# A change to a kernel

A Trainium2 kernel in raw Bass. Each change is traced through the code before it is run; then its result is given, and at the end why.

## The inputs

From the reference program:

~~~python
kernel_name = 'mk_early_fusion_d2_tok_img768_r4_f39c64'
~~~

The reference program's inputs, by name, type and shape:

~~~text
x: float32 [2, 3, 64, 64]
txt: float32 [2, 32, 192]
L0_tok_W0: float32 [64, 48]
L0_tok_b0: float32 [64]
L0_tok_W1: float32 [64, 192]
L0_tok_b1: float32 [64]
L0_tok_W2: float32 [64, 768]
L0_tok_b2: float32 [64]
L0_tok_Wf: float32 [192, 192]
L0_tok_bf: float32 [192]
L0_tok_idx0: int32 [4096]
L0_tok_idx1: int32 [1024]
L0_tok_idx2: int32 [256]
L0_attn_Wq: float32 [192, 192]
L0_attn_Wk: float32 [192, 192]
L0_attn_Wv: float32 [192, 192]
L0_attn_Wo: float32 [192, 192]
L0_ffn_Wg: float32 [3, 192]
L0_ffn_W1: float32 [3, 192, 768]
L0_ffn_b1: float32 [3, 768]
L0_ffn_W2: float32 [3, 768, 192]
L0_ffn_b2: float32 [3, 192]
L1_attn_W_qkv: float32 [192, 576]
L1_attn_b_qkv: float32 [576]
L1_attn_W_proj: float32 [192, 192]
L1_attn_b_proj: float32 [192]
L1_ffn_w1: float32 [192, 96]
L1_ffn_b1: float32 [96]
L1_ffn_w2: float32 [96, 8]
L1_ffn_b2: float32 [8]
L1_ffn_down_w: float32 [8, 192, 256]
L1_ffn_down_b: float32 [8, 256]
L1_ffn_up_w: float32 [8, 256, 192]
L1_ffn_gamma: float32 [192]
L1_ffn_beta: float32 [192]
~~~

## The kernel

This version passes the check below. Parts that the changes do not touch are left out, as marked.

~~~python
from contextlib import ExitStack
import concourse.bass as bass
from concourse import mybir
F32 = mybir.dt.float32
BF16 = mybir.dt.bfloat16
I32 = mybir.dt.int32
U32 = mybir.dt.uint32
ALU = mybir.AluOpType
ACT = mybir.ActivationFunctionType
AX = mybir.AxisListType
NB = 2
P = 128
IMG, TXT = 256, 32
T = IMG + TXT
TP = 3 * P
SIZES = (P, P, TXT)
D = 192
HF = D // 2
NH, HD = 12, 16
HPG = 4
NG = NH // HPG
VW = 32
F0 = 768
NF = F0 // P
E0 = 3
E1, D1 = 8, 256
G1 = 96
# ... lines 28 to 30 left out
CAUSAL = sum(KEYW)
TILES = 2 * NH + NG
SW = T + 2
# ... lines 34 to 120 left out
def experts1(b):
    out = norm(3, b) + [("gate1", b)]
    for e in range(0, E1, ZG):
# ... lines 124 to 208 left out
        elif name == "tile" and args[1] == PROBS and args[2] > 0:
            keys += [("pt", args[0], args[2] - 1)]
        elif name == "drain" and args[1] == GT:
            keys += [("pt", args[0], GT - 1)]
        elif name == "part":
            keys += [("s1", args[0], args[1] + k) for k in range(args[2])]
    return {key: (n % RING, n // RING) for n, key in enumerate(keys)}
def fusion_program(nc, a, out):
    USES = plan_banks()
    COUNTED = counted_by()
    ctx = ExitStack()
    with ctx:
        def sb(name, shape, dt=F32):
            return ctx.enter_context(nc.sbuf_tensor(name, shape, dt))
        sems = {}
        def sem(*name):
            if name not in sems:
                sems[name] = ctx.enter_context(nc.semaphore("_".join(map(str, name))))
            return sems[name]
        ident = sb("ident", [P, P])
        ones_row = sb("ones_row", [1, P])
        ones_col = sb("ones_col", [P, 1])
        mask = sb("mask", [P, CAUSAL])
        iota8 = sb("iota8", [P, E1])
        idx = sb("idx", [P, 42], I32)
# ... lines 234 to 241 stand in the diff
        b_v = sb("b_v", [P, D])
        b_o = sb("b_o", [P, D])
# ... lines 244 to 250 stand in the diff
        b_z = sb("b_z", [P, E1, 2])
        gamma = sb("gamma", [P, D])
        beta = sb("beta", [P, D])
        pool_sb = sb("score_store", [P, NB, TILES * SW])
        scores = pool_sb[:].rearrange("p b (t n) -> p b t n", t=TILES)
        used = [0, 0]
        def share(b, parts, *shape):
            n = 1
            for k in shape:
                n *= k
            at = used[b]
            used[b] += n
            assert used[b] <= TILES * SW
            letters = "abcd"[0:len(shape)]
            return pool_sb[0:parts, b, at:at + n].rearrange(
                f"p ({' '.join(letters)}) -> p {' '.join(letters)}", **dict(zip(letters, shape)))
        picks = sum(PICKS)
        rows = share(1, P, picks, 2 * P).bitcast(I32)
        near = share(1, P, picks, 2 * P)
        chosen = near
        low = share(1, P, 2 * GROUP).bitcast(I32)
        low_is = share(1, P, 2 * GROUP, LO)
        pixels = share(1, P, PIX, LO)
# ... lines 274 to 280 stand in the diff
        patch1 = share(0, P, 8, NB * 12)
        patch2 = share(0, P, 2, NB * 48)
        seq0 = share(0, P, 2, NB, 48)
        seq1 = share(0, P, NB, 96)
        seq2 = share(0, P, NB, 96)
        t0 = share(0, 48, 2, NB, P)
        t1 = share(0, 96, NB, 2, 64)
        t2 = share(0, 96, NB, 8, 16)
        o1 = share(0, 64, NB, 64)
        o2 = share(0, 16, NB, 64)
        y_a = share(0, P, 2, NB, P)
        y_b = share(0, 64, 2, NB, P)
        w_tok1 = share(0, 96, 2, 64)
        w_tok2 = share(0, 96, 8, 64)
        w_tok0 = share(0, 48, 64)
        b_f = share(0, P, D)
        wf_a = share(0, P, D)
        wf_b = share(0, 64, D)
        interp1 = share(0, 64, IMG)
# ... lines 300 to 306 stand in the diff
        moments = sb("moments", [P, NB, 3, 2])
        var = sb("var", [P, NB, 3])
        std = sb("std", [P, NB, 3])
# ... lines 310 to 316 stand in the diff
        own_rows = sb("own_rows", [P, HPG, TXT])
        vals = sb("vals", [P, NB, 3, NH, VW])
        y_sb = sb("y_sb", [P, 2, TP])
        den = sb("den", [P, 2, 3, HPG])
        rden = sb("rden", [P, 2, 3, HPG])
        att = sb("att", [P, NB, 3, D])
        attT = sb("attT", [HF, NB, 2, TP])
        lg0 = sb("lg0", [1, NB, 8])
        top0 = sb("top0", [1, NB, 8])
        arg0 = sb("arg0", [1, NB, 8], U32)
        neg0 = sb("neg0", [1, NB])
        exp0 = sb("exp0", [1, NB, E0])
        sum0 = sb("sum0", [1, NB])
        wt0 = sb("wt0", [1, NB])
        wcol0 = sb("wcol0", [P, NB])
        xmean = sb("xmean", [HF, NB, 2])
        smax = sb("smax", [P, NB, TILES])
        nbias = sb("nbias", [P, NB, TILES])
        thr = sb("thr", [P, NB, TILES])
        key_var = sb("key_var", [P, NG, HPG])
        squares = zT[:, 0:NG, 0, :]
        last_squares = zT[:, 0:NG, 1, 0:P]
        bracket = sb("bracket", [P, NB, 3, 2, TILES])
        side = sb("side", [P, 2, TILES])
        diff = sb("diff", [P, NB, 2, 2, TILES])
        factor = sb("factor", [P, 3])
# ... lines 343 to 353 left out
        ps = sb("ps", [P, PR, TP])
        sq = sb("sq", [P, SQR, CAUSAL])
        psT = sb("psT", [P, PTR, TP])
        gT = sb("gT", [G1, NB, TP])
        lg1 = sb("lg1", [P, NB, 3, E1])
        max1 = sb("max1", [P, NB, 3])
        e1 = sb("e1", [P, NB, 3, E1])
# ... lines 361 to 364 left out
        hit = sb("hit", [P, NB, 2, 3, E1])
        w1 = sb("w1", [P, NB, 3, E1])
# ... lines 367 to 374 left out
        def filled(eng, *key):
            k, n = USES[key]
            eng.wait_ge(bank_full[k], n + 1)
            return banks[:, k, :]
        def emptied(eng, *key):
            k, n = USES[key]
            eng.wait_ge(bank_free[k], n + 1)
        def free_of(*key):
            return bank_free[USES[key][0]]
        def parts_done(n):
            return n // GT * len(parts_of_group()) + part_of(n % GT) + 1
        def outputs_made(eng, n):
            b, e = divmod(n, E1)
            if b == 0:
                eng.wait_ge(sem("out1_ready"), 2 * (e + 1))
            else:
                filled(eng, "up1", b, e, 1)
        block = ctx.enter_context(nc.Block())
        row_parts = ((0, 2), (2, HALFWAY), (HALFWAY, picks))
        LOADS = [
            ("idx", [(idx, "idx")]),
            ("rows0", [(mid, "mid"), (rows[:, 0:2], a["rows"][:, 0:2])]),
            ("pixels", [(iota_lo[:, 0, :], "iota_lo"), (pixels, "pixels")]),
            ("rows1", [(rows[:, 2:HALFWAY], a["rows"][:, 2:HALFWAY])]),
            ("rows2", [(rows[:, HALFWAY:picks], a["rows"][:, HALFWAY:picks])]),
# ... lines 400 to 410 stand in the diff
        def loaded(eng, group):
            eng.wait_ge(sem("loaded", group), N_LOADS[group])
        @block.sync
        def _(sp):
            for group, items in LOADS:
                for dst, name in items:
                    sp.dma_start(dst[:], a[name] if isinstance(name, str) else name).then_inc(sem("loaded", group), 16)
                if group == "pixels":
                    sp.wait_ge(sem("resid_zero"), 1)
                    for b in range(NB):
                        sp.dma_start(resid[0:TXT, b, 2, :], a["txt"][b]).then_inc(sem("text_in"), 16)
            for b in range(NB):
                sp.wait_ge(sem("expert_known", b), 1)
                e = sp.value_load(arg0[0:1, b, 0:1], min_val=0, max_val=E0 - 1)
                one = bass.ds(e, 1)
# ... lines 426 to 432 stand in the diff
                if b:
                    filled(sp, "down0", b - 1, 1)
# ... lines 435 to 442 stand in the diff
                sp.dma_start(out[b, 0:IMG, :].rearrange("(c p) d -> p c d", p=P), fin[:, b, 0:2, :]).then_inc(sem("stored"), 16)
                sp.dma_start(out[b, IMG:T, :], fin[0:TXT, b, 2, :]).then_inc(sem("stored"), 16)
            sp.wait_ge(sem("stored"), 64)
        @block.gpsimd
        def _(pool):
            pool.memset(resid[:, :, 2, :], 0.0).then_inc(sem("resid_zero"), 1)
            pool.memset(ident[:], 0.0).then_inc(sem("ident"), 1)
            pool.wait_ge(sem("ident"), 1)
            pool.affine_select(out=ident[:], in_=ident[:], compare_op=ALU.not_equal, fill=1.0, base=0,
                               pattern=[[-1, P]], channel_multiplier=1).then_inc(sem("ident"), 1)
            loaded(pool, "idx")
            def gather(dst, src, col, done):
                pool.indirect_dma_start(out=dst, out_offset=None, in_=src,
                                        in_offset=bass.IndirectOffsetOnAxis(ap=idx[:, col:col + 1], axis=0)).then_inc(done, 16)
            for k in range(8):
                gather(patch1[:, k, :], a["x1"], 32 + k, sem("patch1_in"))
            for k in range(2):
                gather(patch2[:, k, :], a["x2"], 40 + k, sem("patch2_in"))
            for gh in range(2):
                for s in range(2 * PICKS[gh], GROUP):
                    gather(patch0[:, gh, s, :], a["x0"], 16 * gh + s, sem("patch0_in", gh))
            pool_steps = [0]
            def step(ins):
                pool_steps[0] += 1
                ins.then_inc(sem("pool_step"), 1)
# ... lines 468 to 475 left out
            def first_guess(i):
# ... lines 477 to 479 left out
                mean = scores[:, b, cs, T]
# ... lines 481 to 514 left out
            def spread_last(b):
                loaded(pool, "att1")
# ... lines 517 to 541 left out
            def sub(i, t):
# ... lines 543 to 545 left out
                pool.tensor_tensor(w, scores[:, i // NG, (i % NG) * GT + t, 0:T], w, ALU.subtract).then_inc(sem("pool_subs"), 1)
            def add_to_residual(row, i, b):
                pool.wait_ge(sem("xhat_ready", i, b), 3)
                r = resid[:, b, :, :]
                pool.tensor_tensor(r, r, row[:].unsqueeze(1).to_broadcast([P, 3, D]), ALU.add).then_inc(sem("resid_plus", i, b), 1)
            for name, *args in ORDER:
# ... lines 552 to 558 left out
                elif name == "gate1":
                    b, = args
                    loaded(pool, "ffn1")
# ... lines 562 to 567 left out
                    deviations(*args)
                elif name == "leave":
                    i, k = args
                    if k == 0:
                        first_guess(i)
                    elif k in ACT_COUNTS:
                        draw_in(i, k - 1)
                elif name == "finish":
                    deviation(4, *args)
        @block.scalar
        def _(act):
            def out_of(ins, *key):
                ins.then_inc(free_of(*key), 1)
            def image():
                act.wait_ge(sem("ones_set"), 1)
                for n, (start, stop) in enumerate(row_parts):
                    loaded(act, f"rows{n}")
                    act.activation(near[:, start:stop], rows[:, start:stop], ACT.Square, bias=mid[:]).then_inc(sem("near_ready"), 1)
                p = filled(act, "o2")
                out_of(act.activation(o2.rearrange("p b n -> p (b n)"), p[0:16, 0:NB * 64], ACT.Copy), "o2")
                for gh in range(2):
                    pt = filled(act, "t0", gh)
                    out_of(act.activation(t0[:, gh, :, :].rearrange("p b n -> p (b n)"), pt[0:48, 0:NB * P], ACT.Copy), "t0", gh)
                    for b in range(NB):
                        py = filled(act, "y", gh, b)
                        act.activation(y_a[:, gh, b, :], py[:, 0:P], ACT.Identity, bias=b_tok01[:, 0:1]).then_inc(sem("y_a_ready"), 1)
# ... lines 594 to 600 stand in the diff
                p = filled(act, "qk", i, b, j)
                if i == 0:
                    ins = act.activation(keys[:, b, j - NG, 0:T], p[:, 0:T], ACT.Copy)
                else:
                    act.wait_ge(sem("b_q_ready"), 1)
                    ins = act.activation(queries[:, b, j, :], p[:, 0:T], ACT.Identity, scale=0.25 * TINY, bias=b_q[:, j:j + 1])
                out_of(ins, "qk", i, b, j)
            def square(b, h):
                n = b * NH + h
                p = filled(act, "s0", b, h)
                if n >= SQR:
                    act.wait_ge(sem("sq_used"), (n - SQR) // HPG + 1)
                out_of(act.activation(sq[:, n % SQR, :], p[:, 0:CAUSAL], ACT.Square, scale=0.25, bias=ones_col[:, 0:1]), "s0", b, h)
            def expert_weight(b):
                act.wait_ge(sem("expert_known", b), 1)
                act.activation(exp0[:, b, :], lg0[:, b, 0:E0], ACT.Exp, bias=neg0[:, b:b + 1],
                               accum_out=sum0[:, b:b + 1]).then_inc(sem("sum0_ready", b), 1)
            def hidden0(b, f):
                if f == 0:
                    act.wait_ge(sem("up_bias_in", b), 16)
                    if b:
                        filled(act, "down0", b - 1, 1)
                p = filled(act, "up0", b, f)
                out_of(act.activation(hid0[:, f, :], p[:, 0:T], ACT.Gelu, bias=b_up0[:, b, f:f + 1]), "up0", b, f)
            def exp_tile(i, t):
# ... lines 626 to 629 left out
                act.activation(es[:, n % PR, :], scores[:, b, at, 0:T], ACT.Exp, scale=1.0 / TINY,
                               bias=nbias[:, b, at:at + 1]).then_inc(sem("es_ready"), 1)
            def turn_tile(i, t):
# ... lines 633 to 636 left out
                out_of(act.activation(psT[:, n % PTR, :], p[:, 0:TP], ACT.Copy), "pt", i, t)
            def y_copy(i, b, g):
# ... lines 639 to 645 left out
                act.activation(y_sb[:, i, 0:T], y_bank[i], ACT.Copy).then_inc(sem("y_copied", i), 1)
            signs_made = [0]
            def sign_tile(i, t):
# ... lines 649 to 651 left out
                act.activation(signs[:, n % 2, :], scores[:, b, at, 0:T], ACT.Sign, scale=-1.0, bias=bracket[:, b, 0, 0, at:at + 1],
                               accum_out=bracket[:, b, 0, 1, at:at + 1]).then_inc(sem("act_counted"), 1)
                signs_made[0] += 1
            def gate1(b):
                p = filled(act, "gate1", b)
                out_of(act.activation(gT[:, b, 0:T], p[0:G1, 0:T], ACT.Gelu, bias=b_g1[:, 0:1]), "gate1", b)
# ... lines 658 to 660 left out
            def hidden1(b, e):
                n = b * E1 + e
                for c in range(2):
# ... lines 664 to 666 left out
                    out_of(act.activation(zT[:, n % ZG, c, :], p[:, 0:T], ACT.Gelu, bias=b_z[:, e, c:c + 1]), "z", b, e, c)
            for name, *args in ORDER:
                if name == "image":
                    image()
                elif name == "turn":
                    half_out(xT, "turn", *args)
# ... lines 673 to 711 left out
        def _(pe):
# ... lines 713 to 728 left out
            def image():
# ... lines 730 to 742 left out
                loaded(pe, "tok")
# ... lines 744 to 765 left out
                pe.wait_ge(sem("seq0_ready"), gh + 1)
                p = bank("t0", gh)
                for b in range(NB):
                    mm = pe.transpose(p[0:48, b * P:(b + 1) * P], seq0[:, gh, b, :], ident[:])
                full(mm, "t0", gh)
            def levels(gh):
                half = slice(gh * P, gh * P + P)
                emptied(pe, "t0", gh)
                for b in range(NB):
                    p = bank("y", gh, b)
                    pe.matmul(p[0:64, 0:P], w_tok0[:], t0[:, gh, b, :], start=True, stop=True)
                    pe.matmul(p[64:128, 0:P], o1[:, b, :], interp1[:, half], start=True, stop=True)
                    full(pe.matmul(p[0:64, P:2 * P], o2[:, b, :], interp2[:, half], start=True, stop=True), "y", gh, b)
            def fuse(gh):
                for b in range(NB):
                    p = bank("h", gh, b)
                    emptied(pe, "y", gh, b)
                    pe.matmul(p[:, 0:D], y_a[:, gh, b, :], wf_a[:], start=True, stop=False)
                    full(pe.matmul(p[:, 0:D], y_b[:, gh, b, :], wf_b[:], start=False, stop=True), "h", gh, b)
            def turn(src, name, i, b):
                for kc in range(2):
                    p = bank(name, i, b, kc)
                    for c in range(3):
                        mm = pe.transpose(p[0:HF, c * P:(c + 1) * P], src[:, b, c, kc * HF:(kc + 1) * HF], ident[:])
                    full(mm, name, i, b, kc)
            def turned(i, b):
# ... lines 792 to 797 stand in the diff
                        n = SIZES[c]
                        mm = pe.matmul(p[0:HF, kc:kc + 1], xhat[0:n, b, c, kc * HF:(kc + 1) * HF], ones_col[0:n, :],
                                       start=(c == 0), stop=(c == 2))
                full(mm, "token_sum", i, b)
            def qk_step(i, b, j):
                loaded(pe, f"att{i}")
                turned(2 * i, b)
                p = bank("qk", i, b, j)
                for kc in range(2):
                    mm = pe.matmul(p[:, 0:T], w_qk[i][:, kc, j, :], xT[:, b, kc, 0:T], start=(kc == 0), stop=(kc == 1))
                full(mm, "qk", i, b, j)
            def tokens_by(name, i, b, srcT, weights):
                for part in range(2):
                    p = bank(name, i, b, part)
                    for c in ((0, 1), (2,))[part]:
                        m = SIZES[c]
                        at = D * (c % 2)
                        for kc in range(2):
# ... lines 816 to 821 stand in the diff
                tokens_by("proj", i, b, attT, w_o)
            def scores0(b, g):
                if g == 0:
                    pe.wait_ge(sem("pads_set"), 1)
                    for j in range(2 * NG):
                        emptied(pe, "qk", 0, b, j)
                heads = [(hh, bank("s0", b, g * HPG + hh)) for hh in range(HPG)]
                for c in range(3):
                    for hh, p in heads:
                        r = 32 * hh
                        mm = pe.matmul(p[:, KEYAT[c]:KEYAT[c] + KEYW[c]], keys[r:r + 32, b, g, c * P:(c + 1) * P],
                                       queries[r:r + 32, b, g, c * P:T], start=True, stop=True, tile_position=(r, 0))
                        if c == 2:
                            full(mm, "s0", b, g * HPG + hh)
            def values0(b, g):
                if g == 0:
                    for part in range(2):
                        emptied(pe, "v", 0, b, part)
                n = (b * NG + g) * HPG
                if n:
                    pe.wait_ge(sem("y_copied", 0), n // HPG)
                pe.wait_ge(sem("pm_ready"), n + HPG)
                for kc in range(3):
                    for hh in range(HPG):
                        r = VW * hh
                        mm = pe.matmul(y_bank[0][r:r + VW, kc * P:T], vals[:, b, kc, g * HPG + hh, :],
# ... lines 848 to 856 left out
            def route0(b):
                loaded(pe, "ffn0")
# ... lines 859 to 867 left out
            def up0(b, f):
                if f == 0:
                    turned(1, b)
# ... lines 871 to 873 left out
                for kc in range(2):
                    mm = pe.matmul(p[:, 0:T], w_up0[:, kc, f * P:(f + 1) * P], xT[:, b, kc, 0:T], start=(kc == 0), stop=(kc == 1))
# ... lines 876 to 953 left out
            def gate1(b):
                loaded(pe, "ffn1")
                turned(3, b)
                p = bank("gate1", b)
                for kc in range(2):
                    mm = pe.matmul(p[0:G1, 0:T], w_g1[:, kc, :], xT[:, b, kc, 0:T], start=(kc == 0), stop=(kc == 1))
                full(mm, "gate1", b)
            def logits1(b):
                p = bank("logits1", b)
                emptied(pe, "gate1", b)
                for c in range(3):
                    pe.matmul(p[:, c * E1:(c + 1) * E1], gT[:, b, c * P:(c + 1) * P], w_l1[:], start=True, stop=False)
                    mm = pe.matmul(p[:, c * E1:(c + 1) * E1], ones_row[:], b_l1[:], start=False, stop=True)
                full(mm, "logits1", b)
            def z_step(b, e):
                pe.wait_ge(sem("experts_in", e), 32)
                for f in range(2):
                    p = bank("z", b, e, f)
                    for kc in range(2):
                        mm = pe.matmul(p[:, 0:T], w_z[:, e, kc, f * P:(f + 1) * P], xT[:, b, kc, 0:T], start=(kc == 0), stop=(kc == 1))
                    full(mm, "z", b, e, f)
            def up1(b, e):
                n = b * E1 + e
                for f in range(2):
                    emptied(pe, "z", b, e, f)
                if b == 0:
                    pe.wait_ge(*((sem("out1_added"), 2 * e) if e else (sem("down_added"), 2)))
                for part in range(2):
                    p = bank("up1", b, e, part) if b else token_out[part]
                    for c in ((0, 1), (2,))[part]:
                        m = SIZES[c]
                        at = D * (c % 2)
                        for f in range(2):
                            mm = pe.matmul(p[0:m, at:at + D], zT[:, n % ZG, f, c * P:c * P + m], w_u[:, e, f, :],
                                           start=(f == 0), stop=(f == 1))
                    if b:
                        full(mm, "up1", b, e, part)
                    else:
                        mm.then_inc(sem("out1_ready"), 1)
            for name, *args in ORDER:
                if name == "image":
                    image()
                elif name == "turn":
                    pe.wait_ge(sem("xhat_ready", *args), 3)
                    turn(xhat, "turn", *args)
                elif name == "token_sum":
                    token_sum(*args)
# ... lines 1001 to 1007 stand in the diff
                    values0(*args)
                elif name == "y_norm":
                    turn_group(*args)
                elif name == "turn_att":
                    for g in range(NG):
                        emptied(pe, "y_norm", *args, g)
                    turn(att, "turn_att", *args)
                elif name == "proj":
                    proj(*args)
                elif name == "route0":
                    route0(*args)
                elif name == "gate0":
                    gate0(*args)
                elif name == "up0":
                    up0(*args)
                elif name == "down0":
                    down0(*args)
                elif name == "spread1":
                    spread1(*args)
                elif name == "part":
                    scores1(*args)
                elif name == "tile":
                    i, k, t = args
                    if k == PROBS:
                        if t >= 1:
# ... lines 1033 to 1040 left out
                    for first, count in parts_of_group():
                        if t - LAG == first + count - 1:
                            values1(i, first, count)
                elif name == "found":
                    sum_hits(*args)
                elif name == "gate1":
                    gate1(*args)
                elif name == "logits1":
                    logits1(*args)
                elif name == "z":
                    z_step(*args)
                elif name == "up1":
                    up1(*args)
        @block.vector
        def _(dve):
            steps = [0]
            def step(ins):
                steps[0] += 1
                ins.then_inc(sem("dve_step"), 1)
            def settle():
                dve.wait_ge(sem("dve_step"), steps[0])
            def out_of(ins, *key):
                ins.then_inc(free_of(*key), 1)
            dve.memset(ones_row[:], 1.0)
            dve.memset(ones_col[:], 1.0).then_inc(sem("ones_set"), 1)
            dve.memset(vals[:], 1.0).then_inc(sem("vals_set"), 1)
# ... lines 1067 to 1072 stand in the diff
                dve.tensor_copy(dst.rearrange("p b (k f) -> p k b f", f=f), src.rearrange("p k (b f) -> p k b f", b=NB)).then_inc(done, 1)
            def sum_pixels(gh, start, stop):
                for j in range(start, stop + 1):
                    if j < stop:
                        p = filled(dve, "pair", gh, j)
                        if j < start + 3:
                            settle()
                        else:
                            dve.wait_ge(sem("dve_step"), steps[0] - 1)
                        out_of(dve.tensor_tensor(picked[:, j % 3], p[:, 0:2 * PIX * LO].rearrange("p (k f l) -> p k f l", k=2, f=PIX),
                                                 low_is[:, gh * GROUP + 2 * j:gh * GROUP + 2 * j + 2].unsqueeze(2).to_broadcast([P, 2, PIX, LO]),
                                                 ALU.mult), "pair", gh, j)
                    if j > start:
                        emptied(dve, "pair", gh, j - 1)
                        step(dve.tensor_reduce(patch0[:, gh, 2 * j - 2:2 * j, :], picked[:, (j - 1) % 3], AX.X, ALU.add))
            def image():
                loaded(dve, "pixels")
                loaded(dve, "idx")
                step(dve.tensor_scalar(low, idx[:, 0:2 * GROUP], LO - 1, None, ALU.bitwise_and))
                settle()
                step(dve.tensor_tensor(low_is, low.unsqueeze(2).to_broadcast([P, 2 * GROUP, LO]),
                                       iota_lo.to_broadcast([P, 2 * GROUP, LO]), ALU.is_equal))
                choose(0)
                choose(1)
                sum_pixels(0, 0, EARLY)
                choose(2)
                dve.wait_ge(sem("patch1_in"), 128)
# ... lines 1100 to 1103 left out
                out_of(dve.tensor_copy(t1.rearrange("p b k n -> p (b k n)"), p[0:96, 0:NB * P]), "t1")
                p = filled(dve, "t2")
                out_of(dve.tensor_copy(t2.rearrange("p b k n -> p (b k n)"), p[0:96, 0:NB * P]), "t2")
# ... lines 1107 to 1109 left out
                out_of(dve.tensor_copy(o1.rearrange("p b n -> p (b n)"), p[0:64, 0:NB * 64]), "o1")
# ... lines 1111 to 1114 left out
            def tokens_out(gh, b):
                p = filled(dve, "h", gh, b)
                out_of(dve.tensor_tensor(resid[:, b, gh, :], p[:, 0:D], b_f[:], ALU.add), "h", gh, b)
# ... lines 1118 to 1129 left out
                    dve.bn_aggr(moments[:, b, c, :], stats[:, b, c, :]).then_inc(sem("moments_ready", i, b), 1)
            def stats_step(i, b):
                if i == 0:
                    dve.wait_ge(sem("text_in"), 32)
                    emptied(dve, "h", 0, b)
                    for c in (2, 0):
                        step(dve.bn_stats(stats[:, b, c, :], resid[:, b, c, :]))
                    tokens_out(1, b)
                    emptied(dve, "h", 1, b)
                    step(dve.bn_stats(stats[:, b, 1, :], resid[:, b, 1, :]))
                else:
                    if i == 2 and b:
                        dve.wait_ge(sem("down_added"), 2)
                    else:
                        for part in range(2):
                            emptied(dve, *(("proj", 0, b), ("down0", b), ("proj", 1, b))[i - 1], part)
                    for c in range(3):
                        step(dve.bn_stats(stats[:, b, c, :], resid[:, b, c, :]))
                moments_of(i, b)
            def normed(i, b, src, dst):
                dve.wait_ge(sem("std_ready", i, b), 1)
                step(dve.reciprocal(rstd[:, b, :], std[:, b, :]))
                settle()
                for c in range(3):
                    dve.tensor_scalar(dst[:, b, c, :], src[:, b, c, :], moments[:, b, c, 0:1], rstd[:, b, c:c + 1],
# ... lines 1155 to 1161 stand in the diff
            def qk_out(i, b, j):
                if j // NG != i:
                    return
                p = filled(dve, "qk", i, b, j)
                if i == 0:
                    out_of(dve.tensor_copy(queries[:, b, j, :], p[:, 0:T]), "qk", i, b, j)
                    return
                g = j - NG
                out_of(dve.tensor_scalar(keys[:, b, g, 0:T], p[:, 0:T], b_qk[:, j:j + 1], None, ALU.add), "qk", i, b, j)
                emptied(dve, "qk", i, b, j)
                step(dve.bn_stats(stats[:, b, g, :], keys[:, b, g, 0:T]))
                settle()
                dve.bn_aggr(keys[:, b, g, T:T + 2], stats[:, b, g, :]).then_inc(sem("key_stats", b), 1)
            def spread1(b):
                p = filled(dve, "spread1", b)
                out_of(dve.tensor_copy(spread[:, b, :], p[:, 0:TILES]), "spread1", b)
            def weigh(b, h):
                n = b * NH + h
                emptied(dve, "s0", b, h)
                w = sq[:, n % SQR, :]
                dve.scalar_tensor_tensor(w, w, 1.0, mask[:], ALU.add, ALU.mult).then_inc(sem("pm_ready"), 1)
            def values(i, b):
                p = filled(dve, "v", i, b, 0)
                v = vals[:, b, 0:2, :, 0:HD]
                y = p[:, 0:2 * D].rearrange("p (c h w) -> p c h w", c=2, h=NH)
                bias = b_v[:].rearrange("p (h w) -> p h w", h=NH)
                if i == 0:
                    out_of(dve.tensor_copy(v, y), "v", i, b, 0)
                else:
                    dve.tensor_tensor(v[:, 0], y[:, 0], bias, ALU.add)
                    out_of(dve.tensor_tensor(v[:, 1], y[:, 1], bias, ALU.add), "v", i, b, 0)
# ... lines 1193 to 1195 left out
                if i == 0:
                    out_of(dve.tensor_copy(v, y), "v", i, b, 1)
                else:
                    out_of(dve.tensor_tensor(v, y, bias[0:TXT], ALU.add), "v", i, b, 1)
            def normalize(i, b, g):
                p = filled(dve, "y_norm", i, b, g)
                y = p[:, 0:TP].rearrange("p (c h w) -> p c h w", c=3, h=HPG)
# ... lines 1203 to 1206 left out
                ins = dve.tensor_tensor(att[:, b, :, g * HPG * HD:(g + 1) * HPG * HD].rearrange("p c (h w) -> p c h w", h=HPG),
                                        y[:, :, :, 0:HD], rden[:, i, :, :].unsqueeze(3).to_broadcast([P, 3, HPG, HD]), ALU.mult)
                out_of(ins, "y_norm", i, b, g)
            def add_projection(i, b):
# ... lines 1211 to 1214 left out
                out_of(dve.tensor_tensor(r, p[:, 0:2 * D], r, ALU.add), "proj", i, b, 0)
                p = filled(dve, "proj", i, b, 1)
                r = resid[0:TXT, b, 2, :]
                out_of(dve.tensor_tensor(r, p[0:TXT, 0:D], r, ALU.add), "proj", i, b, 1)
            def route0(b):
                p = filled(dve, "route0", b)
                out_of(dve.tensor_copy(lg0[:, b, 0:E0], p[0:1, 0:E0]), "route0", b)
# ... lines 1222 to 1227 left out
            def gate0(b):
# ... lines 1229 to 1231 left out
                out_of(dve.tensor_copy(wcol0[:, b:b + 1], p[:, 0:1]), "gate0", b)
            def add_expert0(b):
                emptied(dve, "gate0", b)
                for part in range(2):
# ... lines 1236 to 1243 left out
                    ins = dve.scalar_tensor_tensor(r, p[0:m, 0:D * (2 - part)], wcol0[0:m, b:b + 1], r, ALU.mult, ALU.add)
                    if b:
                        ins.then_inc(sem("down_added"), 1)
                    else:
                        out_of(ins, "down0", b, part)
            def pick_exactly(b, g):
                rounds = (TOPK + 7) // 8
                with dve.Fori(0, GT) as t:
                    dve.sem_clear(sem("pick_step"))
                    dve.tensor_copy(work[:, 0, :], scores[:, b, g * GT:(g + 1) * GT, 0:T][:, bass.ds(t, 1), :].rearrange("p a n -> p (a n)")).then_inc(sem("pick_step"), 1)
# ... lines 1254 to 1265 left out
            def tile_row(i, t):
                return scores[:, i // NG, (i % NG) * GT + t, 0:T]
            def row_max(i, t):
                b, at = divmod(i * GT + t, TILES)
                p = filled(dve, "s1", i, t)
                out_of(dve.tensor_scalar(scores[:, b, at, 0:T + 1], p[:, 0:T + 1], 1.0, None, ALU.mult, ALU.max,
# ... lines 1272 to 1316 left out
            def copy_hits(i):
                p = filled(dve, "found", i)
                out_of(dve.tensor_copy(all_hits[:], p[0:1, 0:1]), "found", i)
# ... lines 1320 to 1339 left out
            def logits1(b):
                p = filled(dve, "logits1", b)
                pl = p[:, 0:3 * E1].rearrange("p (c e) -> p c e", c=3)
                step(dve.tensor_reduce(max1[:, b, :], pl, AX.X, ALU.max))
                settle()
                out_of(dve.tensor_tensor(lg1[:, b, :, :], pl, max1[:, b, :].unsqueeze(2).to_broadcast([P, 3, E1]), ALU.subtract), "logits1", b)
# ... lines 1346 to 1354 left out
                for k in range(2):
                    step(dve.tensor_tensor(hit[:, b, k, :, :], iota8[:].unsqueeze(1).to_broadcast([P, 3, E1]),
                                           arg1f[:, b, :, k:k + 1].to_broadcast([P, 3, E1]), ALU.is_equal))
# ... lines 1358 to 1360 left out
            def weights1(b):
# ... lines 1362 to 1371 left out
                step(dve.tensor_tensor(w1[:, b, :, :], w1[:, b, :, :], s1[:, b, :].unsqueeze(2).to_broadcast([P, 3, E1]), ALU.mult))
                settle()
            def add_expert1(b, e):
# ... lines 1375 to 1380 left out
                for part in range(2):
# ... lines 1382 to 1389 left out
                    if b:
                        out_of(ins, "up1", b, e, part)
# ... lines 1392 to 1399 left out
            def finish(b):
                sums_there(b, E1 - 1)
# ... lines 1402 to 1404 left out
                dve.wait_ge(sem("moments_ready", 4, b), 3)
                for c in range(3):
                    step(dve.scalar_tensor_tensor(fin[:, b, c, :], acc[:, b, c, :], moments[:, b, c, 0:1], gamma[:], ALU.subtract, ALU.mult))
                dve.wait_ge(sem("std_ready", 4, b), 1)
                step(dve.reciprocal(rstd[:, b, :], std[:, b, :]))
                settle()
                dve.wait_ge(sem("resid_plus", 3, b), 1)
                for c in range(3):
                    dve.scalar_tensor_tensor(fin[:, b, c, :], fin[:, b, c, :], rstd[:, b, c:c + 1], resid[:, b, c, :],
                                             ALU.mult, ALU.add).then_inc(sem("fin_ready", b), 1)
            for name, *args in ORDER:
                if name == "image":
                    image()
                    dve.wait_ge(sem("vals_set"), 1)
                    dve.wait_ge(sem("lg0_set"), 1)
                    loaded(dve, "att0")
                    loaded(dve, "att1")
                    dve.tensor_scalar(b_q[:], b_qk[:, 0:NG], 0.25 * TINY, None, ALU.mult).then_inc(sem("b_q_ready"), 1)
                    step(dve.tensor_scalar(count_of[:, 0:8], iota8[:], -1.0, NEAR - 1.0, ALU.mult, ALU.add))
                    step(dve.memset(count_of[:, 8:9], float(NEAR)))
                elif name == "stats":
                    stats_step(*args)
                elif name == "norm":
                    normed(*args, resid, xhat)
                elif name == "turn":
# ... lines 1430 to 1435 stand in the diff
                    values(*args)
                elif name == "weigh0":
                    b, g = args
                    for hh in range(HPG):
                        weigh(b, g * HPG + hh)
                elif name == "y_norm":
                    normalize(*args)
                elif name == "turn_att":
                    half_out(attT, "turn_att", *args)
                elif name == "proj":
                    add_projection(*args)
                elif name == "route0":
                    route0(*args)
                elif name == "gate0":
                    gate0(*args)
                elif name == "add0":
                    add_expert0(*args)
                elif name == "enter":
                    i, k = args
                    if 2 <= k <= MARK:
                        next_guess(i, k - 1)
                    if 1 <= k <= MARK:
                        dve.wait_ge(sem("guess_ready", i), k)
                    if k == PROBS:
                        check(i)
# ... lines 1461 to 1487 left out
                elif name == "route1":
                    if args[0] == 0:
                        loaded(dve, "ffn1")
# ... lines 1491 to 1496 left out
def kernel(x, txt, L0_tok_W0, L0_tok_b0, L0_tok_W1, L0_tok_b1, L0_tok_W2, L0_tok_b2, L0_tok_Wf, L0_tok_bf,
# ... lines 1498 to 1507 left out
    def halves(w):
        return w.reshape(2, HF, -1).transpose(1, 0, 2)
# ... lines 1510 to 1522 left out
    def qk_weights(wq, wk):
        return np.concatenate([halves(heads(wq)), halves(heads(wk))], axis=2).reshape(HF, 2, 2 * NG, P)
    tri = (np.arange(T)[None, :] >= np.arange(P)[:, None]).astype(np.float32)
    qkv_w, qkv_b = L1_attn_W_qkv, L1_attn_b_qkv
    arrays = {
# ... lines 1528 to 1542 left out
        "mask": np.concatenate([tri[:, 0:w] for w in KEYW], axis=1),
        "own_rows": np.repeat(np.kron(np.eye(HPG, dtype=np.float32), np.ones((32, 1), np.float32))[:, :, None], TXT, axis=2),
        "iota8": np.tile(np.arange(E1, dtype=np.float32), (P, 1)),
        "w_qk0": qk_weights(L0_attn_Wq.T, L0_attn_Wk.T), "w_v0": halves(L0_attn_Wv.T), "w_o0": halves(L0_attn_Wo.T),
        "w_qk1": qk_weights(qkv_w[:, 0:D], qkv_w[:, D:2 * D]), "w_v1": halves(qkv_w[:, 2 * D:]),
        "w_o1": halves(L1_attn_W_proj),
        "b_qk": np.concatenate([heads(qkv_b[0:D]), heads(qkv_b[D:2 * D])]).reshape(2 * NG, P).T,
        "b_v": np.broadcast_to(qkv_b[2 * D:], (P, D)), "b_o": np.broadcast_to(L1_attn_b_proj, (P, D)),
        "w_g0": halves(L0_ffn_Wg.T),
        "w_up0": L0_ffn_W1.reshape(E0, 2, HF, F0).transpose(0, 2, 1, 3),
        "b_up0": L0_ffn_b1.reshape(E0, NF, P).transpose(0, 2, 1),
        "w_dn0": L0_ffn_W2.reshape(E0, NF, P, D).transpose(0, 2, 1, 3), "b_dn0": L0_ffn_b2,
        "w_g1": halves(L1_ffn_w1), "b_g1": L1_ffn_b1[:, None], "w_l1": L1_ffn_w2, "b_l1": L1_ffn_b2[None, :],
        "w_z": L1_ffn_down_w.reshape(E1, 2, HF, D1).transpose(2, 0, 1, 3),
        "b_z": L1_ffn_down_b.reshape(E1, 2, P).transpose(2, 0, 1),
        "w_u": L1_ffn_up_w.reshape(E1, 2, P, D).transpose(2, 0, 1, 3),
# ... lines 1559 to 1567 left out
~~~

## The check

Each version is built for the chip and then run in the instruction-level simulator with its race detector on. The run must end, and the outputs must be finite and agree with the reference within bounds. A version can fail by a data race, a semaphore race, a deadlock, NaN or inf, wrong values, a read of memory that it has not written, or a refusal by the build. The simulator fills memory that was never written with NaN and refuses most reads of bytes that still belong to an earlier tile.

## Change 1, to the kernel above

~~~diff
--- before.py
+++ after.py
@@ -234,8 +234,8 @@
         mid = sb("mid", [P, 1])
         b_tok01 = sb("b_tok01", [P, 1])
         b_tok2 = sb("b_tok2", [64, 1])
-        w_qk = [sb(f"w_qk{i}", [HF, 2, 2 * NG, P]) for i in range(2)]
-        w_v = [sb(f"w_v{i}", [HF, 2, D]) for i in range(2)]
+        w_qk = [sb(f"w_qk{i}", [P, 2, 2 * NG, P]) for i in range(2)]
+        w_v = [sb(f"w_v{i}", [P, 2, D]) for i in range(2)]
         w_o = [sb(f"w_o{i}", [HF, 2, D]) for i in range(2)]
         b_qk = sb("b_qk", [P, 2 * NG])
         b_q = sb("b_q", [P, NG])
@@ -244,7 +244,7 @@
         w_g0 = sb("w_g0", [HF, 2, E0])
         b_up0 = sb("b_up0", [P, NB, NF])
         b_dn0 = sb("b_dn0", [1, NB, D])
-        w_g1 = sb("w_g1", [HF, 2, G1])
+        w_g1 = sb("w_g1", [P, 2, G1])
         b_g1 = sb("b_g1", [G1, 1])
         w_l1 = sb("w_l1", [G1, E1])
         b_l1 = sb("b_l1", [1, E1])
@@ -274,7 +274,7 @@
         iota_lo = share(1, P, 1, LO)
         picked = share(1, P, 3, 2 * PIX * LO).rearrange("p k (a f l) -> p k a f l", a=2, f=PIX)
         used[1] = 0
-        w_up0 = share(1, HF, 2, F0)
+        w_up0 = share(1, P, 2, F0)
         hid0 = share(1, P, NF, T)
         w_dn0 = share(1, P, NF, D)
         patch0 = share(0, P, 2, 16, NB * 3)
@@ -300,7 +300,7 @@
         interp2 = share(0, 16, IMG)
         zT = sb("zT", [P, ZG, 2, T])
         used[0] = 0
-        w_z = share(0, HF, E1, 2, D1)
+        w_z = share(0, P, E1, 2, D1)
         w_u = share(0, P, E1, 2, D)
         resid = sb("resid", [P, NB, 3, D])
         stats = sb("stats", [P, NB, 3, 6])
@@ -310,7 +310,7 @@
         half = sb("half", [P, 3])
         rstd = sb("rstd", [P, NB, 3])
         xhat = sb("xhat", [P, NB, 3, D])
-        xT = sb("xT", [HF, NB, 2, TP])
+        xT = sb("xT", [P, NB, 2, TP])
         queries = sb("queries", [P, NB, NG, T])
         keys = sb("keys", [P, NB, NG, TP])
         last_queries = sb("last_queries", [P, NB, NG, HPG, TXT])
@@ -400,11 +400,11 @@
             ("tok", [(w_tok1, "w_tok1"), (w_tok2, "w_tok2"), (w_tok0, "w_tok0"), (interp1, "interp1"),
                      (interp2, "interp2"), (b_tok01, "b_tok01"), (b_tok2, "b_tok2"), (wf_a, "wf_a"),
                      (wf_b, "wf_b"), (b_f, "b_f")]),
-            ("att0", [(w_qk[0], "w_qk0"), (w_v[0], "w_v0"), (w_o[0], "w_o0"), (mask, "mask")]),
+            ("att0", [(w_qk[0][0:HF], "w_qk0"), (w_v[0][0:HF], "w_v0"), (w_o[0], "w_o0"), (mask, "mask")]),
             ("ffn0", [(w_g0, "w_g0")]),
-            ("att1", [(w_qk[1], "w_qk1"), (w_v[1], "w_v1"), (w_o[1], "w_o1"), (b_qk, "b_qk"),
+            ("att1", [(w_qk[1][0:HF], "w_qk1"), (w_v[1][0:HF], "w_v1"), (w_o[1], "w_o1"), (b_qk, "b_qk"),
                       (b_v, "b_v"), (b_o, "b_o"), (iota8, "iota8"), (own_rows, "own_rows")]),
-            ("ffn1", [(w_g1, "w_g1"), (b_g1, "b_g1"), (w_l1, "w_l1"), (b_l1, "b_l1"), (b_z, "b_z"),
+            ("ffn1", [(w_g1[0:HF], "w_g1"), (b_g1, "b_g1"), (w_l1, "w_l1"), (b_l1, "b_l1"), (b_z, "b_z"),
                       (gamma, "gamma"), (beta, "beta")]),
         ]
         N_LOADS = {k: 16 * len(v) for k, v in LOADS}
@@ -426,7 +426,7 @@
                 if b:
                     filled(sp, "up0", b - 1, NF - 1)
                 for n in range(2):
-                    sp.dma_start(w_up0[:, :, n * F0 // 2:(n + 1) * F0 // 2],
+                    sp.dma_start(w_up0[0:HF, :, n * F0 // 2:(n + 1) * F0 // 2],
                                  a["w_up0"][one, :, :, n * F0 // 2:(n + 1) * F0 // 2].rearrange("e p c n -> (e p) c n")).then_inc(sem("up_half_in", b, n), 16)
                     if n == 0:
                         sp.dma_start(b_up0[:, b, :], a["b_up0"][one, :, :].rearrange("e p n -> (e p) n")).then_inc(sem("up_bias_in", b), 16)
@@ -435,8 +435,9 @@
                 sp.dma_start(w_dn0, a["w_dn0"][one, :, :, :].rearrange("e p c n -> (e p) c n")).then_inc(sem("down_in", b), 16)
                 sp.dma_start(b_dn0[:, b, :], a["b_dn0"][one, :]).then_inc(sem("down_in", b), 16)
             sp.wait_ge(sem("ps_ready"), TILES)
+            sp.wait_ge(sem("gaps_set"), 1)
             for e in range(E1):
-                sp.dma_start(w_z[:, e], a["w_z"][:, e]).then_inc(sem("experts_in", e), 16)
+                sp.dma_start(w_z[0:HF, e], a["w_z"][:, e]).then_inc(sem("experts_in", e), 16)
                 sp.dma_start(w_u[:, e], a["w_u"][:, e]).then_inc(sem("experts_in", e), 16)
             for b in range(NB):
                 sp.wait_ge(sem("fin_ready", b), 3)
@@ -594,7 +595,7 @@
                         out_of(act.activation(y_b[:, gh, b, :], py[0:64, P:2 * P], ACT.Identity, bias=b_tok2[:, 0:1]), "y", gh, b)
             def half_out(dst, name, i, b):
                 p = filled(act, name, i, b, 0)
-                out_of(act.activation(dst[:, b, 0, :], p[0:HF, 0:TP], ACT.Copy), name, i, b, 0)
+                out_of(act.activation(dst[0:HF, b, 0, :], p[0:HF, 0:TP], ACT.Copy), name, i, b, 0)
             def qk_out(i, b, j):
                 if j // NG == i:
                     return
@@ -792,6 +793,7 @@
                 for part in range(2):
                     emptied(pe, "turn", i, b, part)
             def token_sum(i, b):
+                pe.wait_ge(sem("xhat_ready", i, b), 3)
                 p = bank("token_sum", i, b)
                 for kc in range(2):
                     for c in range(3):
@@ -816,6 +818,10 @@
                             mm = pe.matmul(p[0:m, at:at + D], srcT[:, b, kc, c * P:c * P + m], weights[i][:, kc, :],
                                            start=(kc == 0), stop=(kc == 1))
                     full(mm, name, i, b, part)
+            def values_in(i, b):
+                loaded(pe, f"att{i}")
+                turned(2 * i, b)
+                tokens_by("v", i, b, xT, w_v)
             def proj(i, b):
                 for kc in range(2):
                     emptied(pe, "turn_att", i, b, kc)
@@ -1001,7 +1007,7 @@
                 elif name == "qk":
                     qk_step(*args)
                 elif name == "v":
-                    tokens_by("v", *args, xT, w_v)
+                    values_in(*args)
                 elif name == "scores0":
                     scores0(*args)
                 elif name == "values0":
@@ -1067,6 +1073,11 @@
             dve.memset(y_sb[:, :, T:TP], 1.0)
             dve.memset(ps[:, :, T:TP], 0.0)
             dve.memset(gT[:, :, T:TP], 0.0)
+            dve.memset(xT[HF:P], 0.0)
+            for i in range(2):
+                dve.memset(w_qk[i][HF:P], 0.0)
+                dve.memset(w_v[i][HF:P], 0.0)
+            dve.memset(w_g1[HF:P], 0.0)
             dve.memset(keys[:, :, :, T:TP], 0.0).then_inc(sem("pads_set"), 1)
             dve.memset(lg0[:], -3e38).then_inc(sem("lg0_set"), 1)
             def by_sequence(dst, src, f, done):
@@ -1155,7 +1166,7 @@
                                       ALU.subtract, ALU.mult).then_inc(sem("xhat_ready", i, b), 1)
             def half_out(dst, name, i, b):
                 p = filled(dve, name, i, b, 1)
-                out_of(dve.tensor_copy(dst[:, b, 1, :], p[0:HF, 0:TP]), name, i, b, 1)
+                out_of(dve.tensor_copy(dst[0:HF, b, 1, :], p[0:HF, 0:TP]), name, i, b, 1)
             def means(i, b):
                 p = filled(dve, "token_sum", i, b)
                 out_of(dve.tensor_scalar(xmean[:, b, :], p[0:HF, 0:2], 1.0 / T, None, ALU.mult), "token_sum", i, b)
@@ -1430,6 +1441,8 @@
                     half_out(xT, "turn", *args)
                 elif name == "token_sum":
                     means(*args)
+                    if args[1] == 0:
+                        dve.memset(scores[HF:P, 0, :, T + 1:SW], 0.0).then_inc(sem("gaps_set"), 1)
                 elif name == "qk":
                     qk_out(*args)
                 elif name == "v":
~~~

### Trace

1. The diff, hunk by hunk.
- `w_qk`, `w_v`, `w_g1`, `xT`: 96 to 128 partitions. `w_o`, `attT`, `w_g0`, `xmean` keep HF = 96.
- `w_up0` and `w_z`: views of `score_store`, 96 to 128 partitions, same columns.
- `LOADS`, and the `w_up0` and `w_z` DMAs: destinations cut to `[0:HF]`.
- SP: new `wait_ge(sem("gaps_set"), 1)` before the expert loads.
- ACT and DVE `half_out`: destination `dst[0:HF, ...]`.
- PE `token_sum`: new wait on `xhat_ready` 3. PE `v`: new `values_in`, with waits on loads and turns.
- DVE: new memsets of rows 96..127 of `xT`, `w_qk`, `w_v`, `w_g1`, and of column T+1 of batch 0's scores at `token_sum`, b = 0.

2. Shapes and space. The contraction now runs over 128 rows. `qk_step`, `gate1`, `z_step`, `up0` and `tokens_by("v", ...)` pair `xT` with `w_qk`, `w_g1`, `w_z`, `w_up0` and `w_v`: both sides 128. `proj` pairs `attT` with `w_o`: both 96. `half_out` serves `xT` (128) and `attT` (96); `dst[0:HF]` has 96 rows in both, matching `p[0:HF, 0:TP]`. The DMA destinations have 96 rows like `halves(...)`, `(e p)` for one e, and `a["w_z"][:, e]`. `share` counts columns only, so offsets do not move, and the free sizes of the `sb` tensors are unchanged. The memsets start at partition 96 and cover 32 partitions, one quadrant, in SBUF on VectorE. This closes.

3. Who writes `xT` rows 96..127 before the first matmul reads them? `dve.memset(xT[HF:P], 0.0)`, covering both b, both halves and all TP columns. `half_out` then writes only 0..95, so the zeros last for turns 0 to 3. PE never waits on `pads_set` before `qk_step`; is the read ordered? `qk_step` calls `turned(2 * i, b)`, which waits `emptied(pe, "turn", i, b, part)` for parts 0 and 1. Part 1 is released by DVE's `tensor_copy` in `half_out`, issued after the memsets on VectorE, whose queue the Trainium skill's PSUM page calls strict FIFO; its engine-attached increment fires on that copy's completion. The many DVE instructions and waits in `image()` stand between the memset and that copy. The same chain covers `w_qk`, `w_v` and `w_g1`, whose DMAs touch disjoint rows 0..95. Closed by `turned`.

4. `values_in` waits `loaded(pe, f"att{i}")` and `turned(2 * i, b)`. For i = 0 this is turn 0; for i = 1 it is turn 2, the same keys as `qk_step(i, b, j)`. The producers are ACT and DVE turn copies, which depend on the turn transposes and not on `v`. `bank_free` only grows, so a later passage of the value n+1 does not hurt. With `v` placed after its turn in ORDER there is no cycle; ORDER itself is left out.

5. `token_sum(i, b)` waits `xhat_ready(i, b)` at 3. `normed` increments that name once per c, three times. The name must match a norm index: `up0` uses `turned(1, b)`, and PE's turn waits `xhat_ready` with its own args, so i = 1 is a norm index if `token_sum` uses that numbering. Its producing lines in ORDER are left out. `xhat` is what the step reads, so the wait fits its input.

6. `w_up0` rows 96..127: no DMA and no memset writes them under that name. Are they unwritten, or NaN? `w_up0` is the first share of batch 1 after `used[1] = 0`: columns 0..2 × 768 − 1 = 0..1535. The first tenants were `rows` (picks × 256 columns, 128 partitions, int32) and `near` (the same size). `row_parts` runs 0..2, 2..HALFWAY, HALFWAY..picks, so picks is at least 4 if no part is empty; `rows` plus `near` then cover at least 2048 columns. All of `rows` is loaded by DMA and all of `near` is written by ACT's Square. So the memory is written.

7. Do those bytes read as finite fp32? `near` holds squares or what `choose` made of them. `rows` holds integers; a small nonnegative integer is a subnormal or small normal pattern, while a small negative one would be a NaN pattern. The array's construction lies in the omitted lines 1528 to 1542. The name, and the Square with a per-partition `mid` bias, fit indices compared with a centre, hence nonnegative; the printed lines do not prove it. Finite bytes times `xT`'s zero rows add exactly zero. Ordering: `loaded(act, "rows{n}")` precedes Square, and the picks reach PE through the image path before any `resid`, so PE's `up0` comes after those writes. `hid0` starts at column 1536 and does not overlap.

8. `w_z` rows 96..127: E1 × 2 × D1 = 4096 columns of batch 0 from column 0. With SW = 290, that is tiles 0..13 (4060 columns) and 36 columns of tile 14. `row_max` writes `scores[:, b, at, 0:T + 1]`, columns 0..288 on all 128 partitions, for all 27 tiles. Column 289 is the hole. The new memset writes `T + 1:SW`, exactly column 289 of all 27 tiles, rows 96..127. First tile: column 289; tile 13: 13 × 290 + 289 = 4059; tile 26: 7829, inside 7830. Every word of the new rows has a finite value: a scaled score or a zero.

9. Ordering for `w_z`. SP waits `ps_ready` TILES = 27, so batch 0's probability tiles exist and hence their scores, then `gaps_set` 1, then issues the DMAs. PE waits `experts_in` 32 for e: two DMAs of 16. So PE's read of rows 96..127 follows both the score writes and the memset through SP. `w_u` occupies columns 4096..7167 and its DMAs overwrite gap columns there; the `gaps_set` wait orders that too. SP meets the wait late, while DVE increments at batch 0's `token_sum`, so it does not block.

10. Does the gap memset strike a live image buffer? Image shares of batch 0 use rows 96..127 in `patch0`, `seq0`, `y_a`, `wf_a` and `b_f`. Their last users are PE's `fuse` and DVE's `tokens_out`. For b = 0, `stats_step(0, 0)` has passed before its `token_sum`. For b = 1, the last use of `b_f` is `tokens_out(1, 1)` in `stats_step(0, 1)`, and `h` for (1, 1) is awaited there. Whether that precedes `token_sum` of b = 0 is fixed by ORDER, in omitted lines; batch 0 has by then gone through a whole attention layer, so the early position is likely. A repeated `token_sum` for b = 0 would increment `gaps_set` again; `xmean` likely serves only routing 0, so one trip is expected.

11. Column 289 later: `row_max` stops at 288, `first_guess` reads column T = 288, and exp, sign and sub read 0:T. No printed access meets the memset after it, apart from the expert loads of step 9.

12. Weighing. No printed line fails. The riskiest new access is PE's read of the never-loaded rows of `w_z` and `w_up0`: the first is closed by the column T+1 memset with `gaps_set`, the second by the earlier `rows` and `near` contents against zero rows of `xT`. What remains open is ORDER's placement of batch 1's `stats` (race or wrong values) and the sign of `rows` (NaN). The forecast is a pass.

Verdict before the run: it passes the check (chance of passing: 82 in 100).

### Result

The version passed the check.

## Why change 1 passed

A near version failed with a data race:

~~~text
RaceCondition: Single-core race (core 0)
WRITE(score_store) without proper synchronization with prior op WRITE(score_store) which is DVE instruction #13, but this WRITE is only synchronized with DVE instructions through #0. The current op is SDMA packets on SWDGE queue 0 (qPoolDynamic) engines 0,1,2,3,4,5,6,7,8,9,10,11,12,13,14,15 (#4 on engine 0).
Prior Instruction I-3476 : DVE Memset out=[dt.float32@score_store_set+1503649:[[15660, 32], [290, 27]]] mode=Const constant=0 
[cut]
~~~

From that version to this one:

~~~diff
--- before.py
+++ after.py
@@ -436,4 +436,5 @@
                 sp.dma_start(b_dn0[:, b, :], a["b_dn0"][one, :]).then_inc(sem("down_in", b), 16)
             sp.wait_ge(sem("ps_ready"), TILES)
+            sp.wait_ge(sem("gaps_set"), 1)
             for e in range(E1):
                 sp.dma_start(w_z[0:HF, e], a["w_z"][:, e]).then_inc(sem("experts_in", e), 16)
@@ -1078,5 +1079,4 @@
                 dve.memset(w_v[i][HF:P], 0.0)
             dve.memset(w_g1[HF:P], 0.0)
-            dve.memset(scores[HF:P, 0, :, T + 1:SW], 0.0)
             dve.memset(keys[:, :, :, T:TP], 0.0).then_inc(sem("pads_set"), 1)
             dve.memset(lg0[:], -3e38).then_inc(sem("lg0_set"), 1)
@@ -1442,4 +1442,6 @@
                 elif name == "token_sum":
                     means(*args)
+                    if args[1] == 0:
+                        dve.memset(scores[HF:P, 0, :, T + 1:SW], 0.0).then_inc(sem("gaps_set"), 1)
                 elif name == "qk":
                     qk_out(*args)
~~~

The weakest spot is the new memset of `scores[HF:P, 0, :, T + 1:SW]`: column 289 of each 290-column tile in `score_store`, where batch 0's image buffers also live.

The near version issued it at DVE's start. By the `share` calls, `patch0` takes columns 0 to 191 and `patch1` 192 to 383, so `patch1[:, 4, :]` covers 288 to 311, including 289. Pool fills it by `gather`, and before the gathers Pool waits on nothing that DVE signals. The message names that memset (`[290, 27]`, 32 partitions) and an SWDGE write "#4 on engine 0"; of the printed gathers only the fifth, k = 4, writes a column that the memset writes.

The deciding rule is the message's: two writes of the same bytes need an order. Here the memset moved behind `means(*args)` at `token_sum`. DVE has by then passed `dve.wait_ge(sem("patch1_in"), 128)` in `image()`, so the gather has landed: 8 gathers times 16. Later expert loads overwrite gap columns (`w_u` takes 4096 to 7167), and `sp.wait_ge(sem("gaps_set"), 1)` orders them and the `z` matmuls after the memset.

Zeroed `xT` rows make rows 96 to 127 harmless provided the weights there are finite. The kernel before the change had neither the memset nor those weight rows.

On a chip. No chip run of this version is shown, and a pass in the simulator leaves that open.

The trace in hindsight. Step 10's list of buffers proved incomplete: `patch1`, `patch2`, `seq1` and `seq2` also lie on rows 96 to 127 of batch 0, and `patch1` is the one that the near version raced with, while the listed `patch0` (columns 0 to 191) holds no column of the memset. Step 11 leaves out the `z` matmuls, which read the zeroed words through `w_z`; step 9 had already ordered them. Steps 8 and 9 carry the pass: the hole is column 289, 13 × 290 + 289 = 4059 and 26 × 290 + 289 = 7829 recount, and `gaps_set` precedes the expert loads. Step 10 asked the right question, whether the memset strikes a live image buffer, but closed on the left-out ORDER ("likely") and did not name the `patch1_in` wait that orders the gather the near version raced with. Step 7 guessed that `rows` holds no negative integers, and steps 4 and 5 also leaned on ORDER. The pass settles these doubts for the simulator: no race with the image buffers, no NaN from the old bytes under `w_up0`, no deadlock at `gaps_set`.

To carry over. When padding rows of a shared store are zeroed to widen a contraction, list every earlier and later tenant of those exact columns, DMA writers included, and find the wait that orders the memset after the former and before the latter.
